# A change to a kernel

A Trainium2 kernel in raw Bass. Each change is traced through the code before it is run; then its result is given, and at the end why.

## The reference

~~~python
import numpy as np
import jax
import jax.numpy as jnp
def _softmax(x, axis=-1):
    return jax.nn.softmax(x, axis=axis)
def _gelu(x):
    return jax.nn.gelu(x, approximate=True)
def _silu(x):
    return jax.nn.silu(x)
def _sigmoid(x):
    return jax.nn.sigmoid(x)
def _layernorm(x, axis=-1, eps=1e-05):
    m = jnp.mean(x, axis=axis, keepdims=True)
    v = jnp.var(x, axis=axis, keepdims=True)
    return (x - m) / jnp.sqrt(v + eps)
def _scatter_add(tgt, idx, src, axis=0):
    return tgt.at[idx].add(src)
def _segment_sum(src, seg, n):
    return jax.ops.segment_sum(src, seg, n)
kernel_name = 'mk_adj_preln_d1_adj_r2_a7ce50'
def setup_inputs(seed: int=0):
    np.random.seed(seed)
    _w = jnp.asarray
    def _rec_inputs():
        import jax
        import jax.numpy as jnp
        _gk = jax.random.key(seed)
        x = -0.0005207 + 1.001 * jax.random.normal(jax.random.fold_in(_gk, 1), (8192, 128), jnp.float32)
        _w = (1.0 + jnp.arange(8192, dtype=jnp.float32)) ** (-0.5)
        _w = _w / _w.mean()
        _pij = jnp.clip(0.000488281 * _w[:, None] * _w[None, :], 0.0, 1.0)
        _a = jax.random.uniform(jax.random.fold_in(_gk, 2), (8192, 8192)) < _pij
        _a = jnp.logical_or(_a, jnp.eye(8192, dtype=bool))
        _af = _a.astype(jnp.float32)
        _af = _af * jax.random.uniform(jax.random.fold_in(_gk, 3), (8192, 8192), jnp.float32, 0.05, 1)
        adj = _af
        return (x, adj)
    x, adj = _rec_inputs()
    def _L0_gnn_setup():
        import jax, jax.numpy as jnp
        import numpy as np
        N = 4096
        D_IN = 128
        D_OUT = 128
        key = jax.random.key(seed)
        k1, k2, k3 = jax.random.split(key, 3)
        x = jax.random.normal(k1, (N, D_IN), dtype=jnp.float32)
        adj = jax.random.uniform(k2, (N, N), dtype=jnp.float32)
        W = jax.random.normal(k3, (D_OUT, D_IN), dtype=jnp.float32) * (1.0 / np.sqrt(D_IN))
        return {'x': x, 'adj': adj, 'W': W}
    _L0_gnn_all = _L0_gnn_setup()
    _L0_gnn_in = {k: v for k, v in _L0_gnn_all.items() if k in ('W',)}
    del _L0_gnn_all
    return {'x': x, 'adj': adj, 'L0_gnn_W': _L0_gnn_in['W']}
def reference(x, adj, L0_gnn_W):
    import jax
    import jax.numpy as jnp
    def _L0_gnn_ref(x, adj, W):
        import jax, jax.numpy as jnp
        import numpy as np
        N = 4096
        D_IN = 128
        D_OUT = 128
        A_hat = adj + jnp.eye(adj.shape[0], dtype=adj.dtype)
        d_inv_sqrt = jnp.sum(A_hat, axis=1) ** (-0.5)
        A_norm = d_inv_sqrt[:, None] * A_hat * d_inv_sqrt[None, :]
        support = x @ W.T
        out = A_norm @ support
        return jax.nn.relu(out)
    h = jnp.maximum(_layernorm(x, axis=-1), 0.0)
    x = x + _L0_gnn_ref(h, adj, L0_gnn_W)
    return x
_drawn_inputs = setup_inputs
def setup_inputs(seed=0):
    import zlib
    import numpy as np
    out = dict(_drawn_inputs(seed))
    spreads = {}
    factors = {}
    for name, (base, spread) in spreads.items():
        noise = np.random.default_rng([zlib.crc32(name.encode()), seed]).standard_normal(out[name].shape)
        drawn = base * np.exp(spread * noise) if base else spread * noise
        out[name] = jnp.asarray(drawn.astype(out[name].dtype))
    for name, factor in factors.items():
        out[name] = (out[name] * factor).astype(out[name].dtype)
    return out
~~~

## The kernel

This version passes the check below. Lines that stand in the diff are not repeated here, as marked.

~~~python
import concourse.bass as bass
# ... lines 2 to 21 stand in the diff
        self.loads, self.units, events = [], [], []
        at, where, arrived = 0.0, {}, []
        def event(pos, *what):
            events.append((pos, len(events), what))
        def load(i, j, summed, used):
            arrived.append(len(self.loads) + 1.0)
            self.loads.append((i, j, summed, used))
            return len(self.loads) - 1
        def products(blocks, start, span):
            nonlocal at
            n = len(blocks) * SUB
            for q in range(n):
                i, j = blocks[q // SUB]
                m = where[i, j]
                at = max(at, start + span * q / n, arrived[m])
                event(at, "unit", len(self.units))
# ... lines 38 to 51 stand in the diff
                for s in range(SUB):
                    event(arrived[-1] + s / SUB, "sum", where[b], s)
# ... lines 54 to 79 stand in the diff
        self.timeline = [what for _, _, what in sorted(events)]
        last_use, first = {}, {}
        for pos, e in enumerate(self.timeline):
            m = e[1] if e[0] == "sum" else self.units[e[1]][0] if e[0] == "unit" else None
            if m is not None:
                last_use[m] = pos
        holds = [None] * SLOTS
        self.slots, self.evicted = [], []
        for n in range(len(self.loads)):
            s = min(range(SLOTS), key=lambda s: (-1, s) if holds[s] is None else (last_use[holds[s]], s))
# ... lines 90 to 106 stand in the diff
            return ctx.enter_context(nc.sbuf_tensor(name, shape, dt))
        def pb(name):
# ... lines 109 to 121 stand in the diff
        ident = sb("ident", [P, P])
        w_rows = sb("w_rows", [P, D])
        wT = sb("wT", [P, P])
        xg = sb("xg", [P, SUB, D])
# ... lines 126 to 132 stand in the diff
        minus_mean = sb("minus_mean", [P, SUB])
# ... lines 134 to 143 stand in the diff
        x_out_in = [sem(f"x_out_in{r}") for r in range(2)]
        stored = [sem(f"stored{r}") for r in range(2)]
        ident_ready = sem("ident_ready")
        consts_ready = sem("consts_ready")
# ... lines 148 to 156 stand in the diff
        parked_ready = sem("parked_ready")
        stats_ready = sem("stats_ready")
        moments_ready = sem("moments_ready")
        var_ready = sem("var_ready")
        rstd_ready = sem("rstd_ready")
        shift_ready = sem("shift_ready")
        h_ready = sem("h_ready")
        h_turned = sem("h_turned")
# ... lines 165 to 190 stand in the diff
        uses = []
        for n in range(len(plan.loads)):
            m = plan.evicted[n]
            uses.append(1 if m is None else uses[m] + 1)
# ... lines 195 to 253 stand in the diff
            pool.wait_ge(consts_ready, 1)
            nc.gpsimd.affine_select(out=ident[:], in_=ident[:], compare_op=ALU.not_equal, fill=1.0, base=0,
                                    pattern=[[-1, P]], channel_multiplier=1).then_inc(ident_ready, 1)
            nc.gpsimd.memset(minus_half[:], -0.5).then_inc(consts_ready, 1)
            pool.wait_ge(ident_ready, 1)
            pool.wait_ge(consts_ready, 2)
# ... lines 260 to 269 stand in the diff
                    if g >= 1:
                        pool.wait_ge(h_ready, g)
                    nc.gpsimd.tensor_tensor(out=rstd[:], in0=variance[:], in1=minus_half[:],
                                            op=ALU.pow).then_inc(rstd_ready, 1)
                    pool.wait_ge(rstd_ready, g + 1)
                    nc.gpsimd.tensor_tensor(out=shift[:], in0=minus_mean[:], in1=rstd[:],
                                            op=ALU.mult).then_inc(shift_ready, 1)
                elif e[0] == "scale":
                    g = e[1]
                    pool.wait_ge(degree_ready, g + 1)
                    nc.gpsimd.tensor_tensor(out=factor[:, g, :], in0=degree[:, g, :], in1=minus_half[:],
# ... lines 281 to 297 stand in the diff
        @block.scalar
        def _(act):
            act.wait_ge(wT_made, 1)
# ... lines 301 to 323 stand in the diff
                    for s in range(SUB):
                        last = nc.scalar.activation(h[:, s, :], xg[:, s, :], ACT.Relu, bias=shift[:, s:s + 1],
                                                    scale=rstd[:, s:s + 1])
                    last.then_inc(h_ready, 1)
                elif e[0] == "turned":
                    g = e[1]
                    act.wait_ge(h_turned, g + 1)
                    nc.scalar.copy(hT[:], aux[:]).then_inc(hT_ready, 1)
                elif e[0] == "raw":
# ... lines 333 to 352 stand in the diff
                    last.then_inc(relu_ready, 1)
# ... lines 354 to 383 stand in the diff
                        last = nc.vector.bn_stats(stats[:, s, :], xg[:, s, :])
                    last.then_inc(stats_ready, 1)
                    dve.wait_ge(stats_ready, g + 1)
                    for s in range(SUB):
                        last = nc.vector.bn_aggr(moments[:, s, :], stats[:, s, :])
                    last.then_inc(moments_ready, 1)
# ... lines 390 to 457 stand in the diff
                    pe.wait_ge(wT_ready, 1)
                    if g >= 1:
                        pe.wait_ge(raw_ready, g)
                    for s in range(SUB):
                        last = nc.tensor.transpose(aux[:, s * P:(s + 1) * P], h[:, s, :], ident[:])
                    last.then_inc(h_turned, 1)
                elif e[0] == "project":
                    g = e[1]
                    pe.wait_ge(hT_ready, g + 1)
                    for s in range(SUB):
# ... lines 468 to 473 stand in the diff
                        pe.wait_ge(raw_ready, G)
# ... lines 475 to 481 stand in the diff
    import numpy as np
    import concourse.bacc as bacc
    from concourse.bass_utils import run_bass_kernel_spmd
    nc = bacc.Bacc("TRN2", target_bir_lowering=False, num_devices=1, dynamic_dma_scratch_size=1024)
    arrays = {"x": np.ascontiguousarray(x), "adj": np.ascontiguousarray(adj), "w": np.ascontiguousarray(L0_gnn_W)}
    aps = [nc.dram_tensor(n, a.shape, mybir.dt.from_np(a.dtype), kind="ExternalInput").ap() for n, a in arrays.items()]
    out = nc.dram_tensor("out", arrays["x"].shape, F32, kind="ExternalOutput").ap()
    gcn_kernel(nc, *aps, out)
    return run_bass_kernel_spmd(nc, [arrays], core_ids=[0]).results[0]["out"]
~~~

## The check

Each version is built for the chip and then run in the instruction-level simulator with its race detector on. The run must end, and the outputs must be finite and agree with the reference within bounds. A version can fail by a data race, a semaphore race, a deadlock, NaN or inf, wrong values, a read of memory that it has not written, or a refusal by the build. The simulator fills memory that was never written with NaN and refuses most reads of bytes that still belong to an earlier tile. The race detector takes semaphore waits and drains, with what follows from them, as order. Queue order serves between TensorE's matmuls and transposes, except in the row-tile case below; on another engine it does not order a compute instruction's write after an earlier compute instruction's read, whatever the distance. It also counts as data races, when nothing orders them, two engines on one PSUM bank and 32-partition quadrant, reads included; two matmuls from different row tiles of one tiling mode into one bank and quadrant; and two Pool instructions in which different Q7 cores both read or both write the same 16 partitions, the cores being counted from each operand's start partition. A wait on an engine's compute instruction covers its earlier compute instructions. Most reads of SBUF or PSUM bytes last written under another tensor's name are refused, padding included.

## Change 1, to the kernel above

~~~diff
--- before.py
+++ after.py
@@ -2,20 +2,24 @@
 from concourse import mybir
 from contextlib import ExitStack
 F32 = mybir.dt.float32
-F32R = mybir.dt.float32r
 ALU = mybir.AluOpType
 ACT = mybir.ActivationFunctionType
 AXX = mybir.AxisListType.X
 P = 128
+Q = 32
+NQ = P // Q
 SUB = 4
 B = P * SUB
+M = B // Q
+BAND = 3
 LEAD = 2
-BAND = 2
-SLOTS = 10
-NPT = 3
-NAT = 4
+SLOTS = 16
+NAT = 6
+FETCH_LAG = 4
+DEGREE_LAG = 0.75
+PARK_LAG = 1.5
+GATHER_APART = 1.25
 NACC = BAND + 2
-AHEAD = 2
 class Plan:
     def __init__(self, groups):
         self.groups = groups
@@ -38,14 +42,17 @@
                 self.units.append((m, i, j, q % SUB))
                 if q % SUB == SUB - 1:
                     if j == min(i + BAND, groups - 1):
-                        event(at, "park", i)
+                        event(at + PARK_LAG, "park", i)
+        lead = []
         for g in range(groups):
             held = [(i, g - 1) for i in range(max(0, g - 1 - BAND), g)] if g else []
+            off = held[1:][-LEAD:]
+            held = lead + held[:len(held) - len(off)]
+            lead = off
             left = [(g, j) for j in range(g)]
             far = [(g, j) for j in range(g + BAND + 1, groups)]
             near = [(g, j) for j in range(min(g + BAND, groups - 1), g - 1, -1)]
-            key = {b: (m - 1 if m < LEAD else len(held) + m - 1) / (len(held) + len(left))
-                   for m, b in enumerate(left)}
+            key = {b: (len(held) + m - 1) / (len(held) + len(left)) for m, b in enumerate(left)}
             key |= {b: (m + 0.5) / len(far) for m, b in enumerate(far)}
             for b in sorted(key, key=key.get) + near:
                 where[b] = load(*b, True, b not in far)
@@ -54,26 +61,23 @@
             start = g * groups + 1.0
             for k, what in enumerate(("normalise", "hidden", "turn", "turned", "project", "raw")):
                 event(start + 3 + k, what, g)
-            lead = left[:min(LEAD, g - 1)] if g > 1 else []
-            products(lead + held + left[len(lead):], start + 0.1, groups - 0.2)
-            event((g + 1) * groups + 1.0, "scale", g)
+            products(held + left, start + 0.1, groups - 0.2)
+            event((g + 1) * groups + 1.0, "fold", g)
+            event((g + 1) * groups + 1.0 + DEGREE_LAG, "scale", g)
         g = groups
         start = g * groups + 1.0
-        products([(i, g - 1) for i in range(max(0, g - 1 - BAND), g)], start + 1.2, SUB)
-        done = []
-        for i in range(groups - BAND - 1):
+        products(lead + [(i, g - 1) for i in range(max(0, g - 1 - BAND), g)], start + 0.1, SUB)
+        done = [(start + 8, i) for i in range(groups - BAND - 1, groups)]
+        for i in reversed(range(groups - BAND - 1)):
             blocks = [(i, j) for j in range(i + BAND + 1, groups)]
             for b in blocks:
                 where[b] = load(*b, False, True)
             products(blocks, at, len(blocks))
-            event(at, "gather", i)
             done.append((at, i))
-        rest = [i for i in range(groups - BAND - 1, groups)]
-        for i in rest:
-            pos = start + 8 + 2 * (i - rest[0])
+        pos = 0
+        for ready, i in sorted(done):
+            pos = max(pos + GATHER_APART, ready)
             event(pos, "gather", i)
-            done.append((pos, i))
-        for pos, i in done:
             event(pos + 1, "turn out", i)
             event(pos + 2, "finish", i)
             event(pos + 4, "store", i)
@@ -90,17 +94,30 @@
             self.slots.append(s)
             self.evicted.append(holds[s])
             holds[s] = n
-def sums_on_act(n, s):
-    return s % 2 == 0
+        after = {}
+        for n, m in enumerate(self.evicted):
+            at = -1 if m is None else min(last_use[m] + FETCH_LAG, len(self.timeline) - 1)
+            after.setdefault(max([at] + [k for k in after]), []).append(n)
+        merged = [("fetch", n) for n in after.get(-1, [])]
+        for pos, e in enumerate(self.timeline):
+            merged += [e] + [("fetch", n) for n in after.get(pos, [])]
+        self.timeline = merged
+def sums_on_act(far, i, n, s):
+    if far:
+        return True
+    share = min(1 + 3 * max(i - 2, 0) / 16, 2.5)
+    return s >= SUB - (int(share * (n + 1)) - int(share * n))
 def gcn_kernel(nc, x, adj, w, out):
     N, D = x.shape
     G = N // B
     EPS = 1e-5
     plan = Plan(G)
     units, timeline = plan.units, plan.timeline
-    x_v = x.rearrange("(g s p) d -> g p s d", s=SUB, p=P)
-    out_v = out.rearrange("(g s p) d -> g p s d", s=SUB, p=P)
-    adj_v = adj.rearrange("(g s p) c -> g p s c", s=SUB, p=P)
+    x_v = x.rearrange("(g q t c) d -> g q c t d", q=NQ, t=SUB, c=Q)
+    out_v = out.rearrange("(g q t c) d -> g q c t d", q=NQ, t=SUB, c=Q)
+    block_v = adj.rearrange("(i m r) (j q c) -> i j q r m c", m=M, r=Q, q=NQ, c=P)
+    far_v = adj.rearrange("(i q t r) (j c) -> i j q r t c", q=NQ, t=SUB, r=Q, c=B)
+    assert Q * SUB == P and plan.groups * B == N
     ctx = ExitStack()
     with ctx:
         def sb(name, shape, dt=F32):
@@ -109,13 +126,15 @@
             return ctx.enter_context(nc.psum_tensor(name, [P, B], F32))
         def sem(name):
             return ctx.enter_context(nc.semaphore(name))
-        A = [sb(f"A{r}", [P, SUB, B]) for r in range(SLOTS)]
-        Ah = [sb(f"Ah{r}", [P, B], F32R) for r in range(NAT)]
-        Al = [sb(f"Al{r}", [P, B], F32R) for r in range(NAT)]
-        Sh = sb("Sh", [P, G, SUB, D], F32R)
-        Sl = sb("Sl", [P, G, SUB, D], F32R)
+        A = [sb(f"A{r}", [P, M * P]) for r in range(SLOTS)]
+        AT = [sb(f"AT{r}", [P, B]) for r in range(NAT)]
+        S = sb("S", [P, G, SUB, D])
         parked = sb("parked", [P, G, B])
-        partial = sb("partial", [P, G, SUB, G])
+        near_sums = sb("near_sums", [P, 2, G, M])
+        far_sums = sb("far_sums", [P, 2, SUB, G])
+        near_sum = sb("near_sum", [P, M])
+        far_sum = sb("far_sum", [P, SUB])
+        same_row = sb("same_row", [P, Q])
         degree = sb("degree", [P, G, SUB])
         factor = sb("factor", [P, G, SUB])
         minus_half = sb("minus_half", [P, SUB])
@@ -126,7 +145,7 @@
         h = sb("h", [P, SUB, D])
         hT = sb("hT", [P, B])
         raw = sb("raw", [P, SUB, D])
-        scaled = sb("scaled", [P, SUB, D])
+        spare = sb("spare", [P, SUB, D])
         stats = sb("stats", [P, SUB, 6])
         moments = sb("moments", [P, SUB, 2])
         variance = sb("variance", [P, SUB])
@@ -134,10 +153,10 @@
         rstd = sb("rstd", [P, SUB])
         shift = sb("shift", [P, SUB])
         junk = sb("junk", [P, 2, B], mybir.dt.bfloat16)
-        total, fin, x_out = hT, (scaled, h), (xg, raw)
-        pt = [pb(f"pt{r}") for r in range(NPT)]
+        total, fin, x_out = hT, (spare, h), (xg, raw)
         acc = [pb(f"acc{r}") for r in range(NACC)]
         aux = pb("aux")
+        fold = pb("fold")
         block_in = [sem(f"block_in{r}") for r in range(SLOTS)]
         w_in = sem("w_in")
         x_in = sem("x_in")
@@ -148,9 +167,7 @@
         wT_made = sem("wT_made")
         wT_ready = sem("wT_ready")
         eye_added = sem("eye_added")
-        transposed = sem("transposed")
-        high_ready = sem("high_ready")
-        low_ready = sem("low_ready")
+        unit_ready = sem("unit_ready")
         multiplied = sem("multiplied")
         act_summed = sem("act_summed")
         dve_summed = sem("dve_summed")
@@ -165,26 +182,31 @@
         hT_ready = sem("hT_ready")
         projected = sem("projected")
         raw_ready = sem("raw_ready")
+        same_row_ready = sem("same_row_ready")
+        near_sum_ready = sem("near_sum_ready")
+        folded = sem("folded")
         degree_ready = sem("degree_ready")
         factor_ready = sem("factor_ready")
-        scaled_ready = sem("scaled_ready")
-        sh_ready = sem("sh_ready")
         s_ready = sem("s_ready")
         total_ready = sem("total_ready")
         out_turned = sem("out_turned")
         relu_ready = sem("relu_ready")
         fin_ready = sem("fin_ready")
+        group_of = [i for i, _, _, _ in plan.loads]
+        def far(n):
+            return not plan.loads[n][3]
+        def on_act(n, s):
+            return sums_on_act(far(n), group_of[n], n, s)
         act_sum_no, dve_sum_no = {}, {}
         for e in timeline:
             if e[0] == "sum":
-                to = act_sum_no if sums_on_act(*e[1:]) else dve_sum_no
+                to = act_sum_no if on_act(*e[1:]) else dve_sum_no
                 to[e[1:]] = len(to) + 1
         act_sums_by, dve_sums_by, diagonal_by = {}, {}, {}
         for (n, s), k in act_sum_no.items():
             act_sums_by[n] = k
         for (n, s), k in dve_sum_no.items():
             dve_sums_by[n] = k
-        group_of = [i for i, _, _, _ in plan.loads]
         last_unit = {}
         for k, (n, i, j, t) in enumerate(units):
             last_unit[n] = k
@@ -195,59 +217,59 @@
         parks = [e[1] for e in timeline if e[0] == "park"]
         gathers = [e[1] for e in timeline if e[0] == "gather"]
         rereads = G - BAND - 1
-        def first_of_run(k):
-            return k == 0 or units[k][1] != units[k - 1][1]
-        opened = {}
-        bank_of = []
-        user, emptied, seen = [None] * NACC, [0] * NACC, 0
-        open_bank = {}
-        second = set()
-        ends = {}
+        bank = {}
+        starts = {}
+        row_end = {}
+        emptied_by = {}
+        free = [(b, None) for b in range(NACC)]
         for e in timeline:
             if e[0] == "unit":
                 k = e[1]
-                i = units[k][1]
-                if i not in open_bank:
-                    b = i % NACC
-                    opened[k] = emptied[b]
-                    open_bank[i] = b
-                bank_of.append(open_bank[i])
-                ends[i] = k
+                row = units[k][1], plan.loads[units[k][0]][2]
+                if row not in bank:
+                    starts[row] = k
+                    bank[row], emptied_by[row] = free.pop(0)
+                row_end[row] = k
             elif e[0] == "park" or (e[0] == "gather" and e[1] < rereads):
-                seen += 1
-                emptied[open_bank.pop(e[1])] = seen
-        bank_last = set()
-        tail = {}
-        for k, u in enumerate(units):
-            i = u[1]
-            phase = plan.loads[u[0]][2]
-            tail[i, phase] = k
-        bank_last = set(tail.values())
-        row_end = tail
-        def gather_no(m):
-            return gathers.index([i for i in gathers if i < rereads][m - 1]) + 1
+                free.append((bank[e[1], e[0] == "park"], e))
         def block_there(eng, n):
-            eng.wait_ge(block_in[plan.slots[n]], 16 * uses[n])
+            eng.wait_ge(block_in[plan.slots[n]], 16 * NQ * uses[n])
+        def block_free(eng, n):
+            m = plan.evicted[n]
+            if m is None:
+                return
+            if m in act_sums_by:
+                eng.wait_ge(act_summed, act_sums_by[m])
+            if m in dve_sums_by:
+                eng.wait_ge(dve_summed, dve_sums_by[m])
+            if m in last_unit:
+                eng.wait_ge(unit_ready, last_unit[m] + 1)
+        def load_quadrants(eng, n, quadrants):
+            i, j = plan.loads[n][:2]
+            for q in quadrants:
+                to = A[plan.slots[n]][Q * q:Q * (q + 1), :]
+                if far(n):
+                    to, of = to.rearrange("r (t c) -> r t c", t=SUB), far_v[i, j, q]
+                else:
+                    to, of = to.rearrange("r (m c) -> r m c", m=M), block_v[i, j, q]
+                eng.dma_start(to, of).then_inc(block_in[plan.slots[n]], 16)
+        def by_node(rows):
+            return rows.rearrange("f (q t c) -> f q t c", q=NQ, t=SUB)
+        def nodes_in(eng, to, g, signal):
+            for q in range(NQ):
+                eng.dma_start(to[Q * q:Q * (q + 1)], x_v[g, q]).then_inc(signal, 16)
         block = ctx.enter_context(nc.Block())
         @block.sync
         def _(sp):
             sp.dma_start(w_rows[:], w[:, :]).then_inc(w_in, 16)
-            sp.dma_start(xg[:], x_v[0]).then_inc(x_in, 16)
+            nodes_in(sp, xg, 0, x_in)
             for n, (i, j, summed, used) in enumerate(plan.loads):
                 if summed and n % G == G // 2 and n // G + 1 < G:
                     g = n // G + 1
                     sp.wait_ge(h_ready, g)
-                    sp.dma_start(xg[:], x_v[g]).then_inc(x_in, 16)
-                m = plan.evicted[n]
-                if m is not None:
-                    if m in act_sums_by:
-                        sp.wait_ge(act_summed, act_sums_by[m])
-                    if m in dve_sums_by:
-                        sp.wait_ge(dve_summed, dve_sums_by[m])
-                    if m in last_unit:
-                        sp.wait_ge(transposed, last_unit[m] + 1)
-                sp.dma_start(A[plan.slots[n]][:], adj_v[i][:, :, j * B:(j + 1) * B]).then_inc(
-                    block_in[plan.slots[n]], 16)
+                    nodes_in(sp, xg, g, x_in)
+                block_free(sp, n)
+                load_quadrants(sp, n, (0, 1))
         @block.gpsimd
         def _(pool):
             nc.gpsimd.memset(ident[:], 0.0).then_inc(consts_ready, 1)
@@ -260,10 +282,12 @@
             eyes, fins = 0, 0
             for e in timeline:
                 if e[0] == "sum" and plan.loads[e[1]][0] == plan.loads[e[1]][1]:
-                    n, s = e[1:]
+                    n, t = e[1:]
                     block_there(pool, n)
-                    tile = A[plan.slots[n]][:, s, s * P:(s + 1) * P]
-                    nc.gpsimd.tensor_tensor(out=tile, in0=tile, in1=ident[:], op=ALU.add).then_inc(eye_added, 1)
+                    tile = A[plan.slots[n]][:].rearrange("p (q t c) -> p q t c", q=NQ, t=SUB)[
+                        :, :, t, Q * t:Q * (t + 1)]
+                    nc.gpsimd.tensor_tensor(out=tile, in0=tile, in1=ident[:].rearrange("p (q c) -> p q c", q=NQ),
+                                            op=ALU.add).then_inc(eye_added, 1)
                 elif e[0] == "normalise":
                     g = e[1]
                     pool.wait_ge(var_ready, g + 1)
@@ -281,17 +305,12 @@
                                             op=ALU.pow).then_inc(factor_ready, 1)
                     pool.wait_ge(factor_ready, g + 1)
                     pool.wait_ge(raw_ready, g + 1)
-                    nc.gpsimd.tensor_tensor(out=scaled[:], in0=raw[:],
+                    nc.gpsimd.tensor_tensor(out=S[:, g], in0=raw[:],
                                             in1=factor[:, g, :].unsqueeze(2).broadcast_to([P, SUB, D]),
-                                            op=ALU.mult).then_inc(scaled_ready, 1)
-                    pool.wait_ge(scaled_ready, g + 1)
-                    nc.gpsimd.tensor_copy(Sh[:, g], scaled[:]).then_inc(sh_ready, 1)
-                    pool.wait_ge(sh_ready, g + 1)
-                    nc.gpsimd.tensor_tensor(out=Sl[:, g], in0=scaled[:], in1=Sh[:, g].bitcast(F32),
-                                            op=ALU.subtract).then_inc(s_ready, 1)
+                                            op=ALU.mult).then_inc(s_ready, 1)
                 elif e[0] == "finish":
                     pool.wait_ge(relu_ready, fins + 1)
-                    pool.wait_ge(x_out_in[fins % 2], 16 * (fins // 2 + 1))
+                    pool.wait_ge(x_out_in[fins % 2], 16 * NQ * (fins // 2 + 1))
                     nc.gpsimd.tensor_tensor(out=fin[fins % 2][:], in0=fin[fins % 2][:], in1=x_out[fins % 2][:],
                                             op=ALU.add).then_inc(fin_ready, 1)
                     fins += 1
@@ -301,23 +320,34 @@
             nc.scalar.copy(wT[:], aux[:, 0:P]).then_inc(wT_ready, 1)
             turned_out = fins = stores = 0
             for e in timeline:
-                if e[0] == "unit":
-                    k = e[1]
-                    act.wait_ge(transposed, k + 1)
-                    if k >= NAT:
-                        act.wait_ge(multiplied, k - NAT + 1)
-                    nc.scalar.copy(Ah[k % NAT][:], pt[k % NPT][:]).then_inc(high_ready, 1)
-                elif e[0] == "sum" and sums_on_act(*e[1:]):
+                if e[0] == "fetch":
+                    block_free(act, e[1])
+                    load_quadrants(act, e[1], (2, 3))
+                elif e[0] == "sum" and on_act(*e[1:]):
                     n, s = e[1:]
                     i, j = plan.loads[n][:2]
                     block_there(act, n)
                     if i == j:
-                        act.wait_ge(eye_added, SUB * i + s + 1)
+                        act.wait_ge(eye_added, SUB * (i + 1))
+                    if i >= 2:
+                        act.wait_ge(degree_ready, i - 1)
                     no = act_sum_no[n, s]
                     if no > 2:
                         act.wait_ge(act_summed, no - 2)
-                    nc.scalar.activation(junk[:, no % 2, :], A[plan.slots[n]][:, s, :], ACT.Copy,
-                                         accum_out=partial[:, i, s, j:j + 1]).then_inc(act_summed, 1)
+                    if far(n):
+                        nc.scalar.activation(junk[:, no % 2, :], A[plan.slots[n]][:, s * B:(s + 1) * B], ACT.Copy,
+                                             accum_out=far_sums[:, i % 2, s, j:j + 1]).then_inc(act_summed, 1)
+                    else:
+                        for m in range(SUB * s, SUB * (s + 1)):
+                            last = nc.scalar.activation(
+                                junk[:, no % 2, m % SUB * P:(m % SUB + 1) * P],
+                                A[plan.slots[n]][:, m * P:(m + 1) * P], ACT.Copy,
+                                accum_out=near_sums[:, i % 2, j, m:m + 1])
+                        last.then_inc(act_summed, 1)
+                elif e[0] == "park":
+                    i = e[1]
+                    act.wait_ge(multiplied, row_end[i, True] + 1)
+                    nc.scalar.copy(parked[:, i, :], acc[bank[i, True]][:]).then_inc(parked_ready, 1)
                 elif e[0] == "hidden":
                     g = e[1]
                     act.wait_ge(shift_ready, g + 1)
@@ -333,20 +363,20 @@
                     g = e[1]
                     act.wait_ge(projected, g + 1)
                     if g >= 1:
-                        act.wait_ge(scaled_ready, g)
+                        act.wait_ge(s_ready, g)
                     nc.scalar.copy(raw[:], aux[:]).then_inc(raw_ready, 1)
                 elif e[0] == "turn out":
                     if turned_out == 0:
                         act.wait_ge(s_ready, G)
                     if turned_out >= 2:
                         act.wait_ge(fin_ready, turned_out - 1)
-                    act.dma_start(x_out[turned_out % 2][:], x_v[e[1]]).then_inc(x_out_in[turned_out % 2], 16)
+                    nodes_in(act, x_out[turned_out % 2], e[1], x_out_in[turned_out % 2])
                     turned_out += 1
                 elif e[0] == "finish":
                     i = e[1]
                     act.wait_ge(out_turned, fins + 1)
                     if fins >= 2:
-                        act.wait_ge(stored[fins % 2], 16 * (fins // 2))
+                        act.wait_ge(stored[fins % 2], 16 * NQ * (fins // 2))
                     for s in range(SUB):
                         last = nc.scalar.activation(fin[fins % 2][:, s, :], aux[:, s * D:(s + 1) * D], ACT.Relu,
                                                     scale=factor[:, i, s:s + 1])
@@ -354,30 +384,43 @@
                     fins += 1
                 elif e[0] == "store":
                     act.wait_ge(fin_ready, stores + 1)
-                    act.dma_start(out_v[e[1]], fin[stores % 2][:]).then_inc(stored[stores % 2], 16)
+                    for q in range(NQ):
+                        act.dma_start(out_v[e[1], q], fin[stores % 2][Q * q:Q * (q + 1)]).then_inc(
+                            stored[stores % 2], 16)
                     stores += 1
-            act.wait_ge(stored[0], 16 * (G // 2))
-            act.wait_ge(stored[1], 16 * (G // 2))
+            act.wait_ge(stored[0], 16 * NQ * (G // 2))
+            act.wait_ge(stored[1], 16 * NQ * (G // 2))
         @block.vector
         def _(dve):
+            dve.wait_ge(ident_ready, 1)
+            nc.vector.tensor_reduce(same_row[:], ident[:].rearrange("p (q c) -> p c q", q=NQ), AXX,
+                                    ALU.add).then_inc(same_row_ready, 1)
             fins = 0
             for e in timeline:
                 if e[0] == "unit":
                     k = e[1]
-                    dve.wait_ge(high_ready, k + 1)
-                    nc.vector.tensor_tensor(out=Al[k % NAT][:], in0=pt[k % NPT][:], in1=Ah[k % NAT][:].bitcast(F32),
-                                            op=ALU.subtract).then_inc(low_ready, 1)
-                elif e[0] == "sum" and not sums_on_act(*e[1:]):
+                    n, i, j, t = units[k]
+                    block_there(dve, n)
+                    if i == j:
+                        dve.wait_ge(eye_added, SUB * (i + 1))
+                    if k >= NAT:
+                        dve.wait_ge(multiplied, k - NAT + 1)
+                    nc.vector.transpose(AT[k % NAT][:].rearrange("p (m r) -> p m r", m=M),
+                                        A[plan.slots[n]][:].rearrange("p (m c) -> p m c", m=M)[
+                                            :, :, Q * t:Q * (t + 1)]).then_inc(unit_ready, 1)
+                elif e[0] == "sum" and not on_act(*e[1:]):
                     n, s = e[1:]
                     i, j = plan.loads[n][:2]
                     block_there(dve, n)
                     if i == j:
-                        dve.wait_ge(eye_added, SUB * i + s + 1)
-                    nc.vector.tensor_reduce(partial[:, i, s, j:j + 1], A[plan.slots[n]][:, s, :], AXX,
-                                            ALU.add).then_inc(dve_summed, 1)
+                        dve.wait_ge(eye_added, SUB * (i + 1))
+                    nc.vector.tensor_reduce(near_sums[:, i % 2, j, SUB * s:SUB * (s + 1)],
+                                            A[plan.slots[n]][:, s * B:(s + 1) * B].rearrange(
+                                                "p (m c) -> p m c", m=SUB),
+                                            AXX, ALU.add).then_inc(dve_summed, 1)
                 elif e[0] == "normalise":
                     g = e[1]
-                    dve.wait_ge(x_in, 16 * (g + 1))
+                    dve.wait_ge(x_in, 16 * NQ * (g + 1))
                     if g >= 1:
                         dve.wait_ge(h_ready, g)
                     for s in range(SUB):
@@ -390,68 +433,61 @@
                     dve.wait_ge(moments_ready, g + 1)
                     nc.vector.tensor_scalar(minus_mean[:], moments[:, :, 0], -1.0, None, ALU.mult)
                     nc.vector.tensor_scalar(variance[:], moments[:, :, 1], EPS, None, ALU.add).then_inc(var_ready, 1)
+                elif e[0] == "fold":
+                    g = e[1]
+                    lasts = [n for n in range(len(plan.loads)) if group_of[n] == g and plan.loads[n][2]]
+                    dve.wait_ge(act_summed, max(act_sums_by.get(n, 0) for n in lasts))
+                    dve.wait_ge(dve_summed, max(dve_sums_by.get(n, 0) for n in lasts))
+                    if g >= 1:
+                        dve.wait_ge(folded, g)
+                    ends = min(g + BAND + 1, G)
+                    if ends < G:
+                        nc.vector.tensor_reduce(far_sum[:], far_sums[:, g % 2, :, ends:G], AXX, ALU.add)
+                    nc.vector.tensor_reduce(near_sum[:], near_sums[:, g % 2, 0:ends, :].rearrange("p j m -> p m j"),
+                                            AXX, ALU.add).then_inc(near_sum_ready, 1)
                 elif e[0] == "scale":
                     g = e[1]
-                    lasts = [n for n in range(len(plan.loads)) if group_of[n] == g and plan.loads[n][2]]
-                    dve.wait_ge(act_summed, max(act_sums_by[n] for n in lasts))
-                    dve.wait_ge(dve_summed, max(dve_sums_by[n] for n in lasts))
-                    nc.vector.tensor_reduce(degree[:, g, :], partial[:, g, :, :], AXX, ALU.add).then_inc(degree_ready, 1)
-                elif e[0] == "park":
-                    i = e[1]
-                    dve.wait_ge(multiplied, row_end[i, True] + 1)
-                    nc.vector.tensor_copy(parked[:, i, :], acc[i % NACC][:]).then_inc(parked_ready, 1)
+                    dve.wait_ge(folded, g + 1)
+                    if g + BAND + 1 < G:
+                        nc.vector.tensor_tensor(out=degree[:, g, :], in0=fold[:, 0:SUB], in1=far_sum[:],
+                                                op=ALU.add).then_inc(degree_ready, 1)
+                    else:
+                        nc.vector.tensor_copy(degree[:, g, :], fold[:, 0:SUB]).then_inc(degree_ready, 1)
                 elif e[0] == "gather":
                     i = e[1]
+                    nodes = total[:].rearrange("f (t q c) -> f q t c", q=NQ, t=SUB)
                     if fins >= 1:
                         dve.wait_ge(out_turned, fins)
                     if i < rereads:
                         dve.wait_ge(multiplied, row_end[i, False] + 1)
-                        nc.vector.tensor_tensor(out=total[:], in0=acc[i % NACC][:], in1=parked[:, i, :],
+                        nc.vector.tensor_tensor(out=nodes, in0=by_node(acc[bank[i, False]][:]), in1=by_node(parked[:, i, :]),
                                                 op=ALU.add).then_inc(total_ready, 1)
                     else:
                         dve.wait_ge(parked_ready, parks.index(i) + 1)
-                        nc.vector.tensor_copy(total[:], parked[:, i, :]).then_inc(total_ready, 1)
+                        nc.vector.tensor_copy(nodes, by_node(parked[:, i, :])).then_inc(total_ready, 1)
                     fins += 1
         @block.tensor
         def _(pe):
-            def turn_unit(k):
-                n, i, j, t = units[k]
-                if t == 0:
-                    block_there(pe, n)
-                    if i == j:
-                        pe.wait_ge(eye_added, SUB * (i + 1))
-                if k >= NPT:
-                    pe.wait_ge(low_ready, k - NPT + 1)
-                for s in range(SUB):
-                    last = nc.tensor.transpose(pt[k % NPT][:, s * P:(s + 1) * P],
-                                               A[plan.slots[n]][:, s, t * P:(t + 1) * P], ident[:])
-                last.then_inc(transposed, 1)
             pe.wait_ge(w_in, 16)
             pe.wait_ge(ident_ready, 1)
             nc.tensor.transpose(aux[:, 0:P], w_rows[:], ident[:]).then_inc(wT_made, 1)
             fins = 0
-            turned = 0
             for e in timeline:
                 if e[0] == "unit":
                     k = e[1]
                     n, i, j, t = units[k]
-                    while turned < min(k + AHEAD + 1, len(units)):
-                        turn_unit(turned)
-                        turned += 1
-                    if k in opened and opened[k]:
-                        if opened[k] <= G:
-                            pe.wait_ge(parked_ready, opened[k])
+                    row = i, plan.loads[n][2]
+                    if k == starts[row] and emptied_by[row]:
+                        what, former = emptied_by[row]
+                        if what == "park":
+                            pe.wait_ge(parked_ready, parks.index(former) + 1)
                         else:
-                            pe.wait_ge(total_ready, gather_no(opened[k] - G))
+                            pe.wait_ge(total_ready, gathers.index(former) + 1)
                     if t == 0:
                         pe.wait_ge(s_ready, j + 1)
-                    pe.wait_ge(low_ready, k + 1)
-                    bank = acc[i % NACC]
-                    a, b = Ah[k % NAT], Al[k % NAT]
-                    nc.tensor.matmul(bank[:], Sh[:, j, t, :], a[:], start=k in opened, stop=False)
-                    nc.tensor.matmul(bank[:], Sh[:, j, t, :], b[:], start=False, stop=False)
-                    nc.tensor.matmul(bank[:], Sl[:, j, t, :], a[:], start=False,
-                                     stop=k in bank_last).then_inc(multiplied, 1)
+                    pe.wait_ge(unit_ready, k + 1)
+                    nc.tensor.matmul(acc[bank[row]][:], S[:, j, t, :], AT[k % NAT][:], start=k == starts[row],
+                                     stop=k == row_end[row]).then_inc(multiplied, 1)
                 elif e[0] == "turn":
                     g = e[1]
                     pe.wait_ge(h_ready, g + 1)
@@ -468,6 +504,14 @@
                         last = nc.tensor.matmul(aux[:, s * D:(s + 1) * D], hT[:, s * P:(s + 1) * P], wT[:],
                                                 start=True, stop=True)
                     last.then_inc(projected, 1)
+                elif e[0] == "fold":
+                    g = e[1]
+                    pe.wait_ge(near_sum_ready, g + 1)
+                    pe.wait_ge(same_row_ready, 1)
+                    for q in range(NQ):
+                        last = nc.tensor.matmul(fold[Q * q:Q * (q + 1), 0:SUB], same_row[:],
+                                                near_sum[:, SUB * q:SUB * (q + 1)], start=True, stop=True)
+                    last.then_inc(folded, 1)
                 elif e[0] == "turn out":
                     pe.wait_ge(total_ready, fins + 1)
                     if fins == 0:
@@ -475,7 +519,9 @@
                     else:
                         pe.wait_ge(relu_ready, fins)
                     for s in range(SUB):
-                        last = nc.tensor.transpose(aux[:, s * P:(s + 1) * P], total[:, s * P:(s + 1) * P], ident[:])
+                        last = nc.tensor.transpose(
+                            aux[:, s * P:(s + 1) * P],
+                            total[:, s * P:(s + 1) * P], ident[:])
                     last.then_inc(out_turned, 1)
                     fins += 1
 def kernel(x, adj, L0_gnn_W):
~~~

### Trace

1. Hunks in order.
 - Constants: Q=32, NQ=4, M=16, BAND=3, SLOTS=16, NAT=6, NACC=5, and lags. F32R is gone.
 - Plan: park lag, `lead` now carries deferred held blocks, "fold" event, new gather spacing, "fetch" events merged in.
 - Views: `x_v`, `out_v`, `block_v`, `far_v` by 32-row quadrants.
 - Buffers: A, AT, S, near/far sums, `same_row`, `spare`; PSUM loses `pt`, gains `fold`.
 - Semaphores: `unit_ready`, `folded`, `near_sum_ready`, `same_row_ready`; DMA counts become 16·NQ.
 - Banks come from a free list.
 - SP loads quadrants 0,1; ACT loads 2,3 and parks.
 - DVE transposes units in 32×32 blocks; PE does one fp32 matmul per unit, plus the fold.

2. Does SBUF hold it? Per partition: A 16×8192=131072; AT 12288; S 32768; parked 32768: 208896. Near/far sums 2048+512, near_sum 64, far_sum 16, same_row 128, degree and factor 512, minus_half 16: 212192. ident, w_rows, wT 1536; xg, h, hT, raw, spare 10240: 223968. stats to shift 192, junk 2048: 226208. 224 KiB is 229376; less the 1024 of `dynamic_dma_scratch_size` leaves at most 228352, so at most 2144 bytes remain. Padding six 16-byte tensors adds under 100. PSUM is 5+2=7 banks of 8.

3. Does the block layout meet S? A[32q+r, 128m+c] holds row 32m+r, column 128q+c. Unit t takes columns 32t..32t+31 of each m; the Trainium skill says DVE transposes independent 32×32 blocks, so AT[32q+c, 32m+r] is row 32m+r, column 128q+32t+c. S partition (q,c), slot t, is node 128q+32t+c by `x_v`. They agree, and acc columns come out in natural node order.

4. Gather writes `total` as (t q c) from (q t c), so slice s turned gives partition (q,c) at t=s, matching `factor[:, i, s]`, x and out. The pattern has three free dimensions beside the partition, with one PSUM input only.

5. Identity: A viewed (q t c) at [:, :, t, 32t:32t+32] has m=4q'+t, c=32t+r. Diagonal needs 32m+r=128q+c, that is q'=q; `ident` viewed (q c) is one exactly there. Four additions cover t=0..3.

6. Degree: near_sums[32q+r, j, m] is a partial over 128 columns. `same_row[p,c]` is 1 when p%32==c, so the fold output at partition 32q'+c, column m', is row 128q'+32m'+c. Far tiles place row 128q+32t+r at partition (q,r), slot t. Both orders match. Entries j<ends and j≥ends are all written before reading. Each fold matmul starts its own quadrant, so no flag clears another's bits; they are column tiles, not row tiles.

7. Diagonal deadlock? ACT and DVE sums at s=0 now wait for `SUB * (i + 1)`, which needs Pool's s=3. The diagonal is load 16g+15, arriving at 16g+16; sums sit at .0 to .75, scale at 16g+17.75. Pool has no event between, so it finishes all four first.

8. PE stalls on S_{g-1} before its scale? At g=15 units are about 0.21 apart, so four fall before scale at +0.75, and eight come from `lead`, which use S_{g-2}. At g=1 units are 1.975 apart: one precedes. DVE may run six units ahead, so it reaches "scale".

9. Can ACT wait for a block whose fetch lies later in its own queue? At g=12 residents are 12; left blocks wait about five positions while held blocks retire one per position, giving 13 live of 16. g=8 counts to 13 as well. A victim has been dead about three positions, tens of events, against FETCH_LAG=4. The fetch comes first.

10. Does the free list run dry? Rows g-4..g are open at once, five banks. Row r≥5 takes park r-5's bank, and row 15 takes park 10's. At the end, row 11's reread takes park 11's; gathers free banks while rereads lengthen (two or three open near position 270).

11. Park moved from DVE to ACT, yet gather for i<12 waits `multiplied` and not `parked_ready`. Is `parked[:, i]` ordered? Row 11's reread start waits `parked_ready` for `parks.index(11)+1`=12. A wait on ACT covers its earlier parks 0..11, and `row_end[i, False]` lies after that on PE. So the read is ordered for all twelve.

12. `far_sum`: DVE's fold g overwrites what scale g-1 read on the same engine; `folded, g` does not cover that read. Another path: degree_ready g, Pool, s_ready g, PE unit with j=g-1, `multiplied`, DVE's unit six later. At g=1 unit 6 waits multiplied ≥1; at g=2 unit 14 waits ≥9; both precede the fold. Closed by `dve.wait_ge(multiplied, k - NAT + 1)`. In scale itself, far_sum is visible through near_sum_ready and `folded`.

13. Other reuse. near_sums parity: DVE follows scale g-2's `folded` wait; ACT waits `degree_ready, i - 1`. near_sum: `folded, g`. fold bank: PE's next fold waits near_sum_ready, issued after scale read it. AT: multiplied. raw: `s_ready, g`. junk: no-2, with disjoint m ranges inside a sum. First gather into hT follows PE's project through `multiplied`.

14. Semaphores: a slot gets four DMAs, 64 per use; `block_free` waits on consumers that saw all 64, so no mixed counts. x_in, x_out_in and stored scale to 64 likewise. The tail at 1.25 spacing: relu 1 at 2.0 before turn out 2 at 2.25; store 1 at 4.0 before finish 3 at 4.5.

15. Weighing: nothing found fails. The riskiest new access is gather's read of ACT-written `parked`, closed by the PE wait on parked_ready 12. The residual doubts are the SBUF margin of at most 2144 bytes and builder acceptance of the 3-D transpose and the quadrant fold outputs. A pass is the forecast.

Verdict before the run: it passes the check (chance of passing: 77 in 100).

### Result

The version passed the check.

## Why change 1 passed

A near version failed with a data race:

~~~text
PsumBankConflict: PSUM bank conflict (core 0): PE WRITE(acc0) and the earlier Activation READ(acc0) both use PSUM bank 0, partitions 0-31, and nothing orders them: the earlier instruction is Activation instruction #2475 and engine PE is only synchronized with Activation instructions through #2455.
Prior Instruction I-6986 : ACT TensorCopy wait:S[multiplied]>=712 out=[dt.float32@parked_set+7680:[[8192, 128], [1, 512]]] in=[dt.float32@acc0_set:[[512, 128], [1, 512]]]  update:S[parked_ready]++1
[cut]
~~~

From that version to this one (the hunks that bear on the fault; 3 others are left out):

~~~diff
--- before.py
+++ after.py
@@ -220,35 +218,19 @@
         gathers = [e[1] for e in timeline if e[0] == "gather"]
         rereads = G - BAND - 1
-        def first_of_run(k):
-            return k == 0 or units[k][1] != units[k - 1][1]
-        opened = {}
-        bank_of = []
-        user, emptied, seen = [None] * NACC, [0] * NACC, 0
-        open_bank = {}
-        second = set()
-        ends = {}
+        bank = {}
+        starts = {}
+        row_end = {}
+        emptied_by = {}
+        free = [(b, None) for b in range(NACC)]
         for e in timeline:
             if e[0] == "unit":
                 k = e[1]
-                i = units[k][1]
-                if i not in open_bank:
-                    b = i % NACC
-                    opened[k] = emptied[b]
-                    open_bank[i] = b
-                bank_of.append(open_bank[i])
-                ends[i] = k
+                row = units[k][1], plan.loads[units[k][0]][2]
+                if row not in bank:
+                    starts[row] = k
+                    bank[row], emptied_by[row] = free.pop(0)
+                row_end[row] = k
             elif e[0] == "park" or (e[0] == "gather" and e[1] < rereads):
-                seen += 1
-                emptied[open_bank.pop(e[1])] = seen
-        bank_last = set()
-        tail = {}
-        for k, u in enumerate(units):
-            i = u[1]
-            phase = plan.loads[u[0]][2]
-            tail[i, phase] = k
-        bank_last = set(tail.values())
-        row_end = tail
-        def gather_no(m):
-            return gathers.index([i for i in gathers if i < rereads][m - 1]) + 1
+                free.append((bank[e[1], e[0] == "park"], e))
         def block_there(eng, n):
             eng.wait_ge(block_in[plan.slots[n]], 16 * NQ * uses[n])
@@ -366,5 +348,5 @@
                     i = e[1]
                     act.wait_ge(multiplied, row_end[i, True] + 1)
-                    nc.scalar.copy(parked[:, i, :], acc[i % NACC][:]).then_inc(parked_ready, 1)
+                    nc.scalar.copy(parked[:, i, :], acc[bank[i, True]][:]).then_inc(parked_ready, 1)
                 elif e[0] == "hidden":
                     g = e[1]
@@ -479,5 +461,5 @@
                     if i < rereads:
                         dve.wait_ge(multiplied, row_end[i, False] + 1)
-                        nc.vector.tensor_tensor(out=nodes, in0=by_node(acc[i % NACC][:]), in1=by_node(parked[:, i, :]),
+                        nc.vector.tensor_tensor(out=nodes, in0=by_node(acc[bank[i, False]][:]), in1=by_node(parked[:, i, :]),
                                                 op=ALU.add).then_inc(total_ready, 1)
                     else:
@@ -495,15 +477,16 @@
                     k = e[1]
                     n, i, j, t = units[k]
-                    if k in opened and opened[k]:
-                        if opened[k] <= G:
-                            pe.wait_ge(parked_ready, opened[k])
+                    row = i, plan.loads[n][2]
+                    if k == starts[row] and emptied_by[row]:
+                        what, former = emptied_by[row]
+                        if what == "park":
+                            pe.wait_ge(parked_ready, parks.index(former) + 1)
                         else:
-                            pe.wait_ge(total_ready, gather_no(opened[k] - G))
+                            pe.wait_ge(total_ready, gathers.index(former) + 1)
                     if t == 0:
                         pe.wait_ge(s_ready, j + 1)
                     pe.wait_ge(unit_ready, k + 1)
-                    bank = acc[i % NACC]
-                    nc.tensor.matmul(bank[:], S[:, j, t, :], AT[k % NAT][:], start=k in opened,
-                                     stop=k in bank_last).then_inc(multiplied, 1)
+                    nc.tensor.matmul(acc[bank[row]][:], S[:, j, t, :], AT[k % NAT][:], start=k == starts[row],
+                                     stop=k == row_end[row]).then_inc(multiplied, 1)
                 elif e[0] == "turn":
                     g = e[1]
~~~

The easiest place to break was the reuse of an accumulator bank while the last parks were still pending. The message's ACT copy writes `parked` at offset 7680 = 15·512, so it is park 15. Its wait of 712 is every first-phase unit: 1024 − 312.

The near version fixed the bank by `b = i % NACC` and took `opened[k] = emptied[b]` even when another row still held it. By the plan's positions, row 15 ends at about 260.93 and parks at 262.43. Row 10's reread starts at about 261.68, also on bank 0. The PE writer is therefore likely row 10's first matmul. It waited only for park 10's count, 11, so park 15's read was unordered. Two engines on one bank and quadrant with no order is the conflict named by the message; the Trainium skill calls it a hardware error.

Here a bank enters the pool only at its emptying event, `free.append((bank[e[1], e[0] == "park"], e))`. `free.pop(0)` hands row 10's reread the bank of row 12, parked at about 260.43. Its first matmul then waits `pe.wait_ge(parked_ready, parks.index(former) + 1)`, which is 13. Park reads `bank[i, True]` and gather `bank[i, False]`, each the entry that the matmuls of its own phase use.

The trace in hindsight. The forecast was right. Step 10 came nearest the deciding point: banks come from parks and gathers, and three are indeed open near position 270. It asked only whether the list runs dry. It did not follow row 10's reread past the pending park 15, and step 15 named the read of `parked` as the riskiest access instead. Step 11's wait of 12 recounts correctly, as do the 2144 bytes of step 2 and the spacing in step 14. Step 9's residency figures, "12" and "13 live of 16", were estimates not derived on the page. The pass settles the doubts on the SBUF margin, the 3-D transpose and the quadrant fold outputs for this build and simulator only.

To carry over. When PSUM banks are assigned by simulating a timeline whose evacuations lag the last matmul, check at each reopening that the former owner's evacuation is already placed, and that the first matmul waits for that very evacuation.
